# Two-layer graph neural network with edge messages, normalisation and adjacency propagation

A Trainium2 kernel in raw Bass, and a series of changes to it. Each change is traced through the code, then its result is given.

The kernel runs 64 graphs through a first layer, two graphs per loop trip with the first and last pair unrolled, and splits each graph into 48 units. For every unit PE writes edge pre-activations into one of four `d_bank` tensors, ACT (even units) or DVE (odd units) turns them into indicators, and PE contracts these four units later. Pool, SP and ACT meanwhile prepare the operands of the next graph in buffers chosen by parity, and DVE normalises the layer output of the previous one. After the loop, statistics over all graphs are folded into the second layer's weights, and PE, ACT, DVE and Pool process eight groups of eight graphs. All order between engines comes from explicit semaphores with running counts.

## The inputs

The reference program's inputs, by name, type and shape:

~~~text
x: float32 [64, 128, 64]
adj: float32 [64, 128, 128]
L0_gnn_W1: float32 [128, 192]
L0_gnn_b1: float32 [192]
L0_gnn_W2: float32 [192, 64]
L0_gnn_b2: float32 [64]
L1_gnn_gamma: float32 [64]
L1_gnn_beta: float32 [64]
L1_gnn_W: float32 [64, 64]
L1_gnn_b: float32 [64]
~~~

## The kernel

This version passes the check below. Parts that the changes do not touch are left out, as marked.

~~~python
import concourse.bass as bass
from concourse import mybir
from contextlib import ExitStack
def gnn_kernel(nc, x, adj, W1, b1, W2, b2, gamma, beta, W, bvec, out):
    f32, bf16 = mybir.dt.float32, mybir.dt.bfloat16
    ALU, ACT, AX = mybir.AluOpType, mybir.ActivationFunctionType, mybir.AxisListType
    NB, N, F = x.shape
    H = W1.shape[1]
    EPS = 1e-5
    HU = 4
    UNITS = H // HU
    SETS = 8
    C1, HQ = 3, 2
    HH = H // 2
    HALF_UNITS = UNITS // 2
    PARTS = 3
    PROWS, QROWS = PARTS, PARTS * HU
    QP0 = PROWS * SETS
    BANKS = 4
    LAG = 4
    RING = 4
    BIG = float(2 ** 60)
    PAIRS = NB // 2
    EU = UNITS // 2
    WLOADS, QSTORES = SETS, C1
    assert UNITS == SETS * C1 * HQ and N == 128 and 2 * F == 128
    ctx = ExitStack()
    with ctx:
        def sb(name, shape, dt=f32):
            return ctx.enter_context(nc.sbuf_tensor(name, shape, dt))
        def sem(name):
            return ctx.enter_context(nc.semaphore(name))
        GB = 8
        GROUPS = NB // GB
# ... lines 35 to 39 left out
        at_less = sb("at_less", [128, N])
        x_all = sb("x_all", [128, NB, F])
        x1t_all = sb("x1t_all", [128, PAIRS, N])
        a_in = [sb(f"a_in{i}", [128, N]) for i in range(2)]
# ... lines 44 to 48 left out
        ind_v = [sb(f"ind_v{i}", [128, HU * N], bf16) for i in range(RING)]
        mask = [sb(f"mask{i}", [128, N], bf16) for i in range(2)]
        nmask = [sb(f"nmask{i}", [128, N], bf16) for i in range(2)]
        sums = [sb(f"sums{i}", [128, 2, PARTS + 1, HH]) for i in range(2)]
        hm = sb("hm", [128, 2, HH])
        hm_t = sb("hm_t", [HH, 2, N])
        d_now = [sb(f"d_now{i}", [128, 1]) for i in range(2)]
        rs_now = [sb(f"rs_now{i}", [128, 1]) for i in range(2)]
        x1 = sb("x1", [128, 2, F])
        ln_stats = sb("ln_stats", [128, 6])
        ln_mv = sb("ln_mv", [128, 2])
        ln_var = sb("ln_var", [128, 1])
        ln_rstd = sb("ln_rstd", [128, 1])
        eps = sb("eps", [128, GB])
        half_down = sb("half_down", [128, GB])
        ident = sb("ident", [128, 128])
        neg_big = sb("neg_big", [128, 128], bf16)
        pat_w = sb("pat_w", [128, SETS])
        pat_m = sb("pat_m", [128, HU])
        ones = sb("ones", [1, 128])
        w_raw = sb("w_raw", [128, 2, H])
        w_sign = sb("w_sign", [128, 2, H])
        w_diff = sb("w_diff", [128, 2, H])
# ... lines 72 to 80 left out
        w2_sb = sb("w2_sb", [HH, 2, F])
        lw = sb("lw", [128, F])
        lb_row = sb("lb_row", [1, F])
        gb = sb("gb", [128, 2])
        havg = sb("havg", [128, 128])
        hdif = sb("hdif", [128, 128])
# ... lines 87 to 102 left out
        d_bank = [ctx.enter_context(nc.psum_tensor(f"d_bank{i}", [128, 512], f32)) for i in range(BANKS)]
        s_bank = [ctx.enter_context(nc.psum_tensor(f"s_bank{i}", [128, 512], f32)) for i in range(2)]
        bx = ctx.enter_context(nc.psum_tensor("bx", [128, 512], f32))
        by = ctx.enter_context(nc.psum_tensor("by", [128, 512], f32))
        x_bank = [d_bank[0], d_bank[1], s_bank[0], s_bank[1]]
        a_bank = [d_bank[2], d_bank[3], bx, by]
        q_dram = [nc.dram_tensor(f"q_scratch{i}", (SETS, HU, PARTS, C1, HQ * N), f32, kind="Internal").ap()
                  for i in range(2)]
        p_dram = [nc.dram_tensor(f"p_scratch{i}", (PARTS, HH, HQ * N), f32, kind="Internal").ap()
                  for i in range(2)]
        w1_in, w2_in, b_in, l1_in, x_all_in = (sem(n) for n in ("w1_in", "w2_in", "b_in", "l1_in", "x_all_in"))
        a_loaded, x_loaded = [sem(f"a_loaded{i}") for i in range(2)], sem("x_loaded")
        pool_step, dve_step, act_setup = sem("pool_step"), sem("dve_step"), sem("act_setup")
        pats_ready, ident_ready, weights_ready = sem("pats_ready"), sem("ident_ready"), sem("weights_ready")
        bias_psum, bias_ready, qn_ones = sem("bias_psum"), sem("bias_ready"), sem("qn_ones")
        bias_t_psum, bias_t_ready = sem("bias_t_psum"), sem("bias_t_ready")
        wq_init = [sem(f"wq_init{i}") for i in range(2)]
        mv_init = [sem(f"mv_init{i}") for i in range(2)]
        xt_psum, xt_copied = sem("xt_psum"), sem("xt_copied")
        at_psum, at_copied = sem("at_psum"), sem("at_copied")
        t_psum, t_copied, tq_split, tp_split = (sem(n) for n in ("t_psum", "t_copied", "tq_split", "tp_split"))
        pq_psum, pq_copied, q_split = sem("pq_psum"), sem("pq_copied"), sem("q_split")
        q_stored, p_stored = sem("q_stored"), sem("p_stored")
        wq_loaded, mv_loaded = sem("wq_loaded"), sem("mv_loaded")
        d_done, masks_made = sem("d_done"), sem("masks_made")
        d_for_act, d_for_dve = sem("d_for_act"), sem("d_for_dve")
        act_ind, dve_ind, contracted = sem("act_ind"), sem("dve_ind"), sem("contracted")
        s_copied, hm_step, hm_ready = sem("s_copied"), sem("hm_step"), sem("hm_ready")
        hmt_psum, hmt_copied, l0_psum, l0_added = (sem(n) for n in ("hmt_psum", "hmt_copied", "l0_psum", "l0_added"))
        ln_step, x1_ready, x1_kept = sem("ln_step"), sem("x1_ready"), sem("x1_kept")
        x1t_psum, x1t_copied = sem("x1t_psum"), sem("x1t_copied")
        t_step, q_step, pow_consts = sem("t_step"), sem("q_step"), sem("pow_consts")
        var_ready, rstd_step, rstd_ready = sem("var_ready"), sem("rstd_step"), sem("rstd_ready")
        bn_var, bn_rstd = sem("bn_var"), sem("bn_rstd")
        stats_made, bn_ready, bn_comb, wbn_ready, e_psum = sem("stats_made"), sem("bn_ready"), sem("bn_comb"), sem("wbn_ready"), sem("e_psum")
        shift_ready, e_ready = sem("shift_ready"), sem("e_ready")
        rs_ready, less_ready, at_scaled = sem("rs_ready"), sem("less_ready"), sem("at_scaled")
        nsd_made = sem("nsd_made")
        xw_psum, xe_ready, ax_psum = sem("xw_psum"), sem("xe_ready"), sem("ax_psum")
        zz_ready, zl_ready = sem("zz_ready"), sem("zl_ready")
        y2_ready, g_mv_ready = sem("y2_ready"), sem("g_mv_ready")
        g_step, g_ready, yf_ready = sem("g_step"), sem("g_ready"), sem("yf_ready")
        out_stored = sem("out_stored")
        block = ctx.enter_context(nc.Block())
        def hi(ap):
            return ap.bitcast(bf16)
        def graphs(eng, program):
            program(0, 0, True, False)
            program(1, 1, False, False)
            with eng.Fori(1, PAIRS - 1) as pair:
                program(2 * pair, 0, False, False)
                program(2 * pair + 1, 1, False, False)
            program(NB - 2, 0, False, False, True)
            program(NB - 1, 1, False, True, True)
        @block.sync
        def _(sp):
# ... lines 159 to 167 left out
            def value(v):
                if isinstance(v, int):
                    return v
                reg = sp.alloc_register()
                sp.reg_mov(reg, v)
                return sp.snap(reg, donate=True)
            def counts(n):
                return {"parts": value(n + 1), "wq_before": value(16 * WLOADS * (n - 1)),
                        "mv_before": value(16 * (n - 1)), "d_before": value(EU * (n - 1)),
                        "q_stored": value(16 * QSTORES * (n + 1)), "p_stored": value(16 * (n + 1))}
            def operands(cnt, par, first_use):
                sp.wait_ge(tq_split, cnt["parts"])
                if not first_use:
                    sp.wait_ge(wq_loaded, cnt["wq_before"])
                    sp.wait_ge(mv_loaded, cnt["mv_before"])
                for c1 in range(C1):
                    sp.dma_start(q_dram[par][:, :, :, c1].rearrange("s h i k -> (s h) i k"),
                                 tparts[par][c1:HH:C1, :, 1].rearrange("p i q k -> p i (q k)")).then_inc(q_stored, 16)
                sp.wait_ge(tp_split, cnt["parts"])
                sp.dma_start(p_dram[par].rearrange("i t k -> t i k"),
                             tparts[par][:, :, 0].rearrange("p i q k -> p i (q k)")).then_inc(p_stored, 16)
                if first_use:
                    sp.wait_ge(wq_init[par], C1)
                    sp.wait_ge(mv_init[par], 1)
                else:
                    sp.wait_ge(d_for_dve, cnt["d_before"])
                sp.wait_ge(q_stored, cnt["q_stored"])
                for s in range(SETS):
                    sp.dma_start(wq[par][QP0 + s:QP0 + SETS * QROWS:SETS, :, s].rearrange("r c q k -> r c (q k)"),
                                 q_dram[par][s].rearrange("h i c k -> (h i) c k")).then_inc(wq_loaded, 16)
                sp.wait_ge(p_stored, cnt["p_stored"])
                sp.dma_start(mv[par][0:QP0].rearrange("p h c q k -> p (h c q k)"),
                             p_dram[par].rearrange("i (s m) k -> (i s) (m k)", s=SETS)).then_inc(mv_loaded, 16)
            operands(counts(0), 0, True)
            sp.dma_start(x_all[:, :, :], x.rearrange("b j f -> j b f")).then_inc(x_all_in, 16)
            for i in range(2):
                rows = slice(F * i, F * i + F)
                sp.dma_start(lw[rows], W).then_inc(l1_in, 16)
                sp.dma_start(gb[rows, 0:1], gamma.rearrange("(c a) -> c a", a=1)).then_inc(l1_in, 16)
                sp.dma_start(gb[rows, 1:2], beta.rearrange("(c a) -> c a", a=1)).then_inc(l1_in, 16)
            sp.dma_start(lb_row[:, :], bvec.rearrange("(a h) -> a h", a=1)).then_inc(l1_in, 16)
            def graph(b, par, first, last, last_pair=False):
                ahead, done, pairs_done = value(b + 2), value(b + 1), value(b // 2 + 1)
                cnt = counts(b + 1)
                if not last_pair:
                    sp.wait_ge(at_psum, done)
                    sp.wait_ge(d_done, done)
                    sp.dma_start(a_in[par][:, :], adj[bass.ds(ahead, 1)].rearrange("a j k -> (a j) k"))\
                        .then_inc(a_loaded[par], 16)
                if par == 0 and not last_pair:
                    sp.wait_ge(xt_psum, pairs_done)
                    sp.dma_start(x_in[:, :, :], x[bass.ds(ahead, 2)].rearrange("b j f -> j b f"))\
                        .then_inc(x_loaded, 16)
                if not last:
                    operands(cnt, 1 - par, first)
            graphs(sp, graph)
            for g in range(GROUPS):
                sp.wait_ge(yf_ready, g + 1)
                sp.dma_start(out[GB * g:GB * g + GB].rearrange("b j o -> j b o"), x_all[:, GB * g:GB * g + GB])\
                    .then_inc(out_stored, 16)
            sp.wait_ge(out_stored, 16 * GROUPS)
        @block.gpsimd
        def _(pool):
            steps = [0]
            def link(ins):
                steps[0] += 1
                ins.then_inc(pool_step, 1)
                pool.wait_ge(pool_step, steps[0])
# ... lines 236 to 239 left out
            for i in range(PROWS):
                link(nc.gpsimd.affine_select(out=pat_w[:, :], in_=pat_w[:, :], compare_op=ALU.not_equal, fill=1.0,
                                             base=-SETS * i, pattern=[[-1, SETS]], channel_multiplier=1))
            rows = SETS * PARTS
            link(nc.gpsimd.memset(pat_m[:, :], 1.0))
            link(nc.gpsimd.affine_select(out=pat_m[:, :], in_=pat_m[:, :], compare_op=ALU.is_ge, fill=0.0,
                                         base=-QP0, pattern=[[-rows, HU]], channel_multiplier=1))
            nc.gpsimd.affine_select(out=pat_m[:, :], in_=pat_m[:, :], compare_op=ALU.is_ge, fill=0.0,
                                    base=QP0 + rows - 1, pattern=[[rows, HU]], channel_multiplier=-1)\
                .then_inc(pats_ready, 1)
            for i in range(2):
# ... lines 251 to 253 left out
            def split_t(n, par):
                for t in (1, 0):
                    pool.wait_ge(t_copied, 2 * n + 2 - t)
                    for i in range(1, PARTS):
                        part = tparts[par][:, i, t].rearrange("p q k -> p (q k)")
                        before = tparts[par][:, i - 1, t].rearrange("p q k -> p (q k)")
                        if i == 2:
                            pool.wait_ge(t_step, 2 * n + (1 if t else 2))
                        nc.gpsimd.tensor_tensor(part, before, hi(before)[:, 1::2], ALU.subtract)\
                            .then_inc(t_step if i == 1 else tq_split if t else tp_split, 1)
            def split_q(n, par):
                pool.wait_ge(pq_copied, n + 1)
                nc.gpsimd.tensor_tensor(pn[par][:, :], pn[par][:, :], b1_all[:, :], ALU.add).then_inc(q_step, 1)
                for i in range(1, PARTS):
                    t = qn[par]
                    if i == 2:
                        pool.wait_ge(q_step, 2 * n + 2)
                    nc.gpsimd.tensor_tensor(t[:, i], t[:, i - 1], hi(t[:, i - 1])[:, 1::2], ALU.subtract)\
                        .then_inc(q_step if i == 1 else q_split, 1)
            def degree_power(n, par):
                pool.wait_ge(d_done, n + 1)
                nc.gpsimd.tensor_tensor(rs_now[par][:, :], d_now[par][:, :], half_down[:, 0:1], ALU.pow)\
                    .then_inc(rs_ready, 1)
            def subtract_identity(n):
                pool.wait_ge(at_copied, n + 1)
                if not (isinstance(n, int) and n == 0):
                    pool.wait_ge(at_scaled, n)
                nc.gpsimd.tensor_tensor(at_less[:, :], at_raw[:, :], ident[:, :], ALU.subtract)\
                    .then_inc(less_ready, 1)
            def finish_hm(o, par, first):
# ... lines 284 to 286 left out
                nc.gpsimd.tensor_tensor(hm[:, :, :], pn[par][:, :].rearrange("p (t h) -> p t h", t=2),
                                        sums[par][:, :, PARTS], ALU.mult).then_inc(hm_step, 1)
                for i in range(PARTS):
                    pool.wait_ge(hm_step, PARTS * o + i + 1)
                    nc.gpsimd.tensor_tensor(hm[:, :, :], hm[:, :, :], sums[par][:, :, i], ALU.subtract)\
                        .then_inc(hm_ready if i == PARTS - 1 else hm_step, 1)
            def rstd(o):
                pool.wait_ge(var_ready, o + 1)
                nc.gpsimd.tensor_tensor(ln_var[:, :], ln_mv[:, 1:2], eps[:, 0:1], ALU.add).then_inc(rstd_step, 1)
                pool.wait_ge(rstd_step, o + 1)
                nc.gpsimd.tensor_tensor(ln_rstd[:, :], ln_var[:, :], half_down[:, 0:1], ALU.pow)\
                    .then_inc(rstd_ready, 1)
            split_t(0, 0)
            pool.wait_ge(pow_consts, 2)
# ... lines 301 to 303 left out
            split_q(0, 0)
            def graph(b, par, first, last, last_pair=False):
                if not last:
                    split_t(b + 1, 1 - par)
                    degree_power(b + 1, 1 - par)
                if not first:
                    finish_hm(b - 1, 1 - par, isinstance(b, int) and b == 1)
                if not last:
                    subtract_identity(b + 1)
                if not first:
                    rstd(b - 1)
                if not last:
                    split_q(b + 1, 1 - par)
                if par == 0 and not first:
                    keep_x1(b)
            def keep_x1(b):
                pool.wait_ge(x1_ready, b)
                pool_copy = nc.gpsimd.tensor_copy(x_all[:, bass.ds(b - 2, 2)], x1[:, :, :])
                pool_copy.then_inc(x1_kept, 1)
# ... lines 323 to 328 left out
            def add_x(g):
                pool.wait_ge(zl_ready, g + 1)
                if g == 0:
                    pool.wait_ge(x1_kept, PAIRS)
                nc.gpsimd.tensor_tensor(x_all[:, GB * g:GB * g + GB], zz[g], x_all[:, GB * g:GB * g + GB], ALU.add)\
                    .then_inc(y2_ready, 1)
# ... lines 335 to 350 left out
        def _(act):
            def fill_mv(i):
                nc.scalar.activation(mv[i][:, :, :, :, :].rearrange("p h c q k -> p h (c q k)"),
                                     pat_m[:, :].unsqueeze(2).broadcast_to([128, HU, C1 * HQ * N]), ACT.Copy)\
                    .then_inc(mv_init[i], 1)
            def fill_wq(i, c):
                nc.scalar.activation(wq[i][:, c].rearrange("p s q k -> p s (q k)"),
                                     pat_w[:, :].unsqueeze(2).broadcast_to([128, SETS, HQ * N]), ACT.Copy)\
                    .then_inc(wq_init[i], 1)
            def copy_xt(pair):
                act.wait_ge(xt_psum, pair + 1)
                nc.scalar.activation(xt[:, :], by[:, 0:N], ACT.Copy).then_inc(xt_copied, 1)
            def copy_t_q(n, par, first_use):
                act.wait_ge(t_psum, n + 1)
                if not first_use:
                    act.wait_ge(q_stored, 16 * QSTORES * (n - 1))
                    act.wait_ge(p_stored, 16 * (n - 1))
                nc.scalar.activation(tparts[par][:, 0, 1].rearrange("p q k -> p (q k)"),
                                     bx[0:HH, HQ * N:2 * HQ * N], ACT.Copy).then_inc(t_copied, 1)
            def copy_t_p(par):
                for q in range(HQ):
                    ins = nc.scalar.activation(tparts[par][:, 0, 0, q], bx[0:HH, N * q:N * q + N], ACT.Identity,
                                               bias=b1t_all[:, q:q + 1])
                ins.then_inc(t_copied, 1)
            def copy_at(n, first_use):
                act.wait_ge(at_psum, n + 1)
                if not first_use:
                    act.wait_ge(masks_made, n)
                    act.wait_ge(less_ready, n)
                nc.scalar.activation(at_raw[:, :], by[:, 0:N], ACT.Copy).then_inc(at_copied, 1)
            def scale_at(n, par):
                act.wait_ge(less_ready, n + 1)
                act.wait_ge(rs_ready, n + 1)
                nc.scalar.activation(at_all[:, bass.ds(n, 1)].rearrange("p a k -> p (a k)"), at_less[:, :],
                                     ACT.Identity, scale=rs_now[par][:, 0:1]).then_inc(at_scaled, 1)
            def copy_pq(n, par, first_use):
                act.wait_ge(pq_psum, n + 1)
                if not first_use:
                    act.wait_ge(contracted, UNITS * (n - 1))
                    act.wait_ge(hm_ready, n - 1)
                nc.scalar.activation(pn[par][:, :], bx[:, 0:H], ACT.Copy)
                nc.scalar.activation(qn[par][:, 0], bx[:, H:2 * H], ACT.Copy).then_inc(pq_copied, 1)
            def copy_sums(b, par, half, first_use):
                act.wait_ge(contracted, UNITS * b + HALF_UNITS * (half + 1))
                if not first_use and half == 0:
                    act.wait_ge(hm_ready, b - 1)
                nc.scalar.activation(sums[par][:, half].rearrange("p i h -> p (i h)"),
                                     s_bank[half][:, 0:(PARTS + 1) * HH], ACT.Copy).then_inc(s_copied, 1)
            def copy_hmt(o, first_use):
                act.wait_ge(hmt_psum, o + 1)
                if not first_use:
                    act.wait_ge(l0_psum, o)
                nc.scalar.activation(hm_t[:, :, :].rearrange("p t k -> p (t k)"), by[0:HH, 0:2 * N], ACT.Copy)\
                    .then_inc(hmt_copied, 1)
            def copy_x1t(pair):
                act.wait_ge(x1t_psum, pair + 1)
                nc.scalar.activation(x1t_all[:, bass.ds(pair, 1)].rearrange("p a k -> p (a k)"), by[:, 0:N], ACT.Copy)\
                    .then_inc(x1t_copied, 1)
# ... lines 409 to 412 left out
            fill_wq(0, 1)
            act.wait_ge(bias_t_ready, 1)
            copy_t_q(0, 0, True)
            copy_t_p(0)
# ... lines 417 to 421 left out
            def graph(b, par, first, last, last_pair=False):
                for v in range(EU):
                    act.wait_ge(d_for_act, EU * b + v + 1)
                    if not (first and v < RING):
                        act.wait_ge(contracted, UNITS * b + 2 * (v - RING) + 1)
                    nc.scalar.activation(ind_a[v % RING][:, :], d_bank[2 * v % BANKS][:, :], ACT.Sigmoid, scale=BIG)\
                        .then_inc(act_ind, 1)
                    if v == 0 and not last:
                        copy_t_q(b + 1, 1 - par, first)
                    if v == 1 and not last:
                        copy_t_p(1 - par)
                    if v == 3 and not first:
                        copy_sums(b - 1, 1 - par, 1, True)
                    if v == 5 and not last:
                        copy_at(b + 1, False)
                    if v == 9 and first:
                        scale_at(0, 0)
                    if v == 21 and not last:
                        scale_at(b + 1, 1 - par)
                    if v == 11 and not first:
                        copy_hmt(b - 1, isinstance(b, int) and b == 1)
                    if v == 14:
                        copy_sums(b, par, 0, isinstance(b, int) and b < 2)
                    if v == 17 and not last:
                        copy_pq(b + 1, 1 - par, first)
                    if v == 19 and par == 0 and not last_pair:
                        copy_xt(b // 2 + 1)
                    if v == 23 and par == 0 and not first:
                        copy_x1t(b // 2 - 1)
# ... lines 451 to 454 left out
            def copy_xe(g):
                act.wait_ge(xw_psum, g + 1)
                nc.scalar.activation(xe[g].rearrange("p b f -> p (b f)"), x_bank[g % 4][:, :], ACT.Copy)\
                    .then_inc(xe_ready, 1)
            def normalise(g):
                act.wait_ge(g_ready, g + 1)
                for k in range(GB):
                    y = x_all[:, GB * g + k]
                    ins = nc.scalar.activation(y, y, ACT.Identity, bias=g_shift[g % 2][:, k:k + 1],
                                               scale=g_scale[g % 2][:, k:k + 1])
                ins.then_inc(yf_ready, 1)
            AHEAD = 5
# ... lines 467 to 473 left out
        def _(dve):
            steps = [0]
            def link(ins):
                steps[0] += 1
                ins.then_inc(dve_step, 1)
                dve.wait_ge(dve_step, steps[0])
# ... lines 480 to 485 left out
            dve.wait_ge(ident_ready, 1)
            nc.vector.tensor_scalar(neg_big[:, :], ident[:, :], -BIG, None, ALU.mult)
            dve.wait_ge(w1_in, 32)
            nc.vector.tensor_tensor(w_sign[:, 0], w_raw[:, 0], w_raw[:, 1], ALU.add)
            link(nc.vector.tensor_scalar(w_sign[:, 1], w_raw[:, 1], -1.0, None, ALU.mult))
            dve.wait_ge(b_in, 32)
            nc.vector.tensor_copy(w_diff[:, :, :], w_sign[:, :, :])
            link(nc.vector.tensor_copy(b1_diff[:, :], b1_row[:, :]))
            def even_units(ap, a, b):
                return ap.rearrange("p (v k h) -> p v k h", k=2, h=HU)[:, a:b, 0]
            for dst, src in ((w_diff[:, 0], w_sign[:, 0]), (w_diff[:, 1], w_sign[:, 1]),
                             (b1_diff[:, :], b1_row[:, :])):
                ins = nc.vector.tensor_tensor(even_units(dst, BANKS // 2, EU), even_units(src, BANKS // 2, EU),
                                              even_units(src, 0, EU - BANKS // 2), ALU.subtract)
            link(ins)
            def reorder(dst, src):
                for q in range(HQ):
                    ins = nc.vector.tensor_copy(
                        dst[:, q].rearrange("p (m c) -> p c m", c=C1),
                        src.rearrange("p (c q m) -> p c q m", c=C1, q=HQ)[:, :, q])
                return ins
            def weights(i):
                rows = slice(F * i, F * i + F)
                for t in range(2):
                    reorder(w_t[i][rows, t], w_diff[rows, t])
                nc.vector.tensor_copy(w_nat[i][rows, 0], w_sign[rows, 0])
                return nc.vector.tensor_copy(w_nat[i][rows, 1], w_raw[rows, 1])
            def fill_wq(i, c):
                dve.wait_ge(pats_ready, 1)
                nc.vector.tensor_copy(wq[i][:, c].rearrange("p s q k -> p s (q k)"),
                                      pat_w[:, :].unsqueeze(2).broadcast_to([128, SETS, HQ * N]))\
                    .then_inc(wq_init[i], 1)
            reorder(b1_t[:, :, :], b1_diff[:, :])
            weights(0).then_inc(weights_ready, 1)
            dve.wait_ge(bias_t_psum, 1)
            nc.vector.tensor_copy(b1t_all[:, :], s_bank[1][0:HH, 0:HQ]).then_inc(bias_t_ready, 1)
            fill_wq(0, 0)
            dve.wait_ge(bias_psum, 1)
            nc.vector.tensor_copy(b1_all[:, :], s_bank[0][:, 0:H])
            link(nc.vector.tensor_copy(b2_parts[:, 0], s_bank[0][:, H:H + F]))
            link(nc.vector.tensor_tensor(b2_parts[:, 1], b2_parts[:, 0], hi(b2_parts[:, 0])[:, 1::2], ALU.subtract))
            nc.vector.tensor_tensor(b2_parts[:, 2], b2_parts[:, 1], hi(b2_parts[:, 1])[:, 1::2], ALU.subtract)\
                .then_inc(bias_ready, 1)
            def degree(n, par):
                dve.wait_ge(a_loaded[par], 16 * (n // 2 + 1))
                nc.vector.tensor_reduce(d_now[par][:, :], a_in[par][:, :], AX.X, ALU.add).then_inc(d_done, 1)
            def make_masks(n, par):
                dve.wait_ge(at_copied, n + 1)
                at = at_raw[:, :]
                nc.vector.tensor_scalar(mask[par][:, :], at, 0.0, None, ALU.is_gt)
                nc.vector.tensor_scalar(nmask[par][:, :], at, 0.0, None, ALU.is_le).then_inc(masks_made, 1)
            def negative_root(n, par):
                dve.wait_ge(rs_ready, n + 1)
                nc.vector.scalar_tensor_tensor(out=nsd_all[:, bass.ds(n, 1)], in0=d_now[par][:, :], scalar=-1.0,
                                               in1=rs_now[par][:, :], op0=ALU.mult, op1=ALU.mult)\
                    .then_inc(nsd_made, 1)
            def norm_step(o, par, k):
                xo = x_all[:, bass.ds(o, 1)].rearrange("p a f -> p (a f)")
                if k == 0:
                    dve.wait_ge(l0_psum, o + 1)
                    if isinstance(o, int) and o == 0:
                        dve.wait_ge(x_all_in, 16)
                    if par == 0 and not (isinstance(o, int) and o == 0):
                        dve.wait_ge(x1_kept, o // 2)
                        dve.wait_ge(x1t_psum, o // 2)
                    nc.vector.tensor_tensor(x1[:, par], xo, bx[:, 0:F], ALU.add).then_inc(l0_added, 1)
                elif k == 1:
                    dve.wait_ge(l0_added, o + 1)
                    nc.vector.bn_stats(ln_stats[:, :], x1[:, par]).then_inc(ln_step, 1)
                elif k == 2:
                    nc.vector.bn_aggr(ln_mv[:, :], ln_stats[:, :]).then_inc(var_ready, 1)
                elif k == 3:
                    dve.wait_ge(rstd_ready, o + 1)
                    nc.vector.tensor_scalar(x1[:, par], x1[:, par], ln_mv[:, 0:1], ln_rstd[:, 0:1],
                                            ALU.subtract, ALU.mult).then_inc(x1_ready, 1)
            degree(0, 0)
            make_masks(0, 0)
            weights(1).then_inc(weights_ready, 1)
            negative_root(0, 0)
            for c in range(C1 - 1):
                fill_wq(1, c)
            def graph(b, par, first, last, last_pair=False):
                for w in range(EU):
                    if w == 16 and not first:
                        dve.wait_ge(ln_step, b)
                    dve.wait_ge(d_for_dve, EU * b + w + 1)
                    if not (first and w < RING):
                        dve.wait_ge(contracted, UNITS * b + 2 * (w - RING) + 2)
                    nc.vector.scalar_tensor_tensor(
                        out=ind_v[w % RING][:, :].rearrange("p (h k) -> p h k", k=N),
                        in0=d_bank[(2 * w + 1) % BANKS][:, :].rearrange("p (h k) -> p h k", k=N), scalar=0.0,
                        in1=mask[par][:, :].unsqueeze(1).broadcast_to([128, HU, N]),
                        op0=ALU.is_gt, op1=ALU.mult).then_inc(dve_ind, 1)
                    if w == 2 and not last:
                        degree(b + 1, 1 - par)
                    if w in (14, 15, 16, 19) and not first:
                        norm_step(b - 1, 1 - par, min(w - 14, 3))
                    if w == 18 and not last:
                        make_masks(b + 1, 1 - par)
                    if w == 21 and not last:
                        negative_root(b + 1, 1 - par)
                    if last_pair and w % 6 == 5 and (w // 6 < 3 or last):
                        chunk_stats(4 * par + w // 6 - par)
            def chunk_stats(i):
                w = PAIRS * N // 8
                dve.wait_ge(x1t_copied, (i + 1) * PAIRS // 8)
                nc.vector.bn_stats(bn_st[:, i], x1t_all[:, :, :].rearrange("p a k -> p (a k)")[:, w * i:w * i + w])\
                    .then_inc(stats_made, 1)
            graphs(dve, graph)
            link(nc.vector.memset(havg[:, :], 0.0))
            link(nc.vector.memset(hdif[:, :], 0.0))
            for i in range(2):
                for j in range(2):
                    r, c = slice(F * i, F * i + F), slice(F * j, F * j + F)
                    src = ident[r, r]
                    link(nc.vector.tensor_scalar(havg[r, c], src, 0.5, None, ALU.mult))
                    link(nc.vector.tensor_scalar(hdif[r, c], src, -0.5 if i else 0.5, None, ALU.mult))
            for k in range(4):
                if k == 2:
                    dve.wait_ge(ln_step, NB)
                norm_step(NB - 1, 1, k)
            chunk_stats(7)
            dve.wait_ge(stats_made, 8)
            nc.vector.bn_aggr(bn_mv[:, :], bn_st[:, :, :].rearrange("p a b -> p (a b)")).then_inc(bn_ready, 1)
            dve.wait_ge(bn_comb, 1)
            link(nc.vector.tensor_copy(bn[:, 0:3], bx[:, 0:3]))
            link(nc.vector.tensor_tensor(bn[:, 3:4], bn[:, 2:3], bn[:, 2:3], ALU.mult))
            nc.vector.tensor_scalar(bn[:, 3:4], bn[:, 3:4], bn[:, 1:2], EPS, ALU.add, ALU.add).then_inc(bn_var, 1)
            dve.wait_ge(bn_rstd, 1)
            dve.wait_ge(l1_in, 112)
            link(nc.vector.tensor_tensor(bn[:, 5:6], bn[:, 4:5], gb[:, 0:1], ALU.mult))
            for i in range(2):
                r = slice(F * i, F * i + F)
                ins = nc.vector.tensor_scalar(w_bn[r, i], lw[r], bn[r, 5:6], None, ALU.mult)
            ins.then_inc(wbn_ready, 1)
            link(nc.vector.tensor_tensor(bn[:, 6:7], bn[:, 0:1], bn[:, 5:6], ALU.mult))
            link(nc.vector.tensor_tensor(bn[:, 7:8], gb[:, 1:2], bn[:, 6:7], ALU.subtract))
            nc.vector.tensor_copy(shift[:, :], bn[0:F, 7:8].broadcast_to([F, PARTS])).then_inc(shift_ready, 1)
            dve.wait_ge(e_psum, 1)
            link(nc.vector.tensor_copy(e_parts[:, 0], by[0:PARTS, 0:F]))
            for i in range(1, PARTS):
                link(nc.vector.tensor_tensor(e_parts[:, i], e_parts[:, i - 1], hi(e_parts[:, i - 1])[:, 1::2],
                                             ALU.subtract))
            link(nc.vector.tensor_scalar(e_sel[:, :], e_parts[:, 0], ident[0:PARTS, 0:1], None, ALU.mult))
            for i in range(1, PARTS):
                ins = nc.vector.scalar_tensor_tensor(out=e_sel[:, :], in0=e_parts[:, i], scalar=ident[0:PARTS, i:i + 1],
                                                     in1=e_sel[:, :], op0=ALU.mult, op1=ALU.add)
                if i < PARTS - 1:
                    link(ins)
            ins.then_inc(e_ready, 1)
            def grouped(bank):
                return bank[:, :].rearrange("p (b f) -> p b f", f=F)
            def scale_ax(g):
                dve.wait_ge(ax_psum, g + 1)
                if g == 0:
                    dve.wait_ge(nsd_made, NB)
                nc.vector.tensor_tensor(zz[g], grouped(a_bank[g % 4]),
                                        nsd_all[:, GB * g:GB * g + GB].unsqueeze(2).broadcast_to([128, GB, F]),
                                        ALU.mult).then_inc(zz_ready, 1)
            def leaky(g):
                dve.wait_ge(zz_ready, g + 1)
                nc.vector.scalar_tensor_tensor(out=zz[g], in0=zz[g], scalar=0.01, in1=zz[g],
                                               op0=ALU.mult, op1=ALU.max).then_inc(zl_ready, 1)
            def stats(g):
                i = g % 2
# ... lines 651 to 659 left out
                nc.vector.tensor_scalar(g_mv[i][:, :, 0], g_mv[i][:, :, 0], -1.0, None, ALU.mult)
                nc.vector.tensor_scalar(g_mv[i][:, :, 1], g_mv[i][:, :, 1], EPS, None, ALU.add).then_inc(g_mv_ready, 1)
            for g in range(GROUPS + 1):
                if g < GROUPS:
# ... lines 664 to 668 left out
        def _(pe):
            def transpose_xt(pair):
                pe.wait_ge(x_loaded, 16 * (pair + 1))
                nc.tensor.transpose(by[:, 0:N], x_in[:, :, :].rearrange("p b f -> p (b f)"), ident[:, :])\
                    .then_inc(xt_psum, 1)
            def transpose_at(n, par):
                pe.wait_ge(a_loaded[par], 16 * (n // 2 + 1))
                nc.tensor.transpose(by[:, 0:N], a_in[par][:, :], ident[:, :]).then_inc(at_psum, 1)
            def project_t(n, par):
                for t in range(2):
                    for q in range(HQ):
                        k = (HQ * t + q) * N
                        ins = nc.tensor.matmul(bx[0:HH, k:k + N], w_t[par][:, t, q], xt[:, :], start=True, stop=True)
                ins.then_inc(t_psum, 1)
            def project_pq(n, par):
                nc.tensor.matmul(bx[:, 0:2 * H], xt[:, :], w_nat[par][:, :, :].rearrange("p t h -> p (t h)"),
                                 start=True, stop=True).then_inc(pq_psum, 1)
            def transpose_hm(o):
                pe.wait_ge(hm_ready, o + 1)
                for t in range(2):
                    ins = nc.tensor.transpose(by[0:HH, N * t:N * t + N], hm[:, t], ident[:, :])
                ins.then_inc(hmt_psum, 1)
            def layer0(o, par):
                pe.wait_ge(hmt_copied, o + 1)
                for t in range(2):
                    nc.tensor.matmul(bx[:, 0:F], hm_t[:, t], w2_sb[:, t], start=(t == 0), stop=False)
                for i in range(PARTS):
                    ins = nc.tensor.matmul(bx[:, 0:F], mask[par][:, :], hi(b2_parts[:, i])[:, 1::2],
                                           start=False, stop=(i == PARTS - 1))
                ins.then_inc(l0_psum, 1)
            def transpose_x1(pair):
                pe.wait_ge(x1_ready, 2 * pair + 2)
                nc.tensor.transpose(by[:, 0:N], x1[:, :, :].rearrange("p b f -> p (b f)"), ident[:, :])\
                    .then_inc(x1t_psum, 1)
# ... lines 703 to 730 left out
            transpose_at(0, 0)
            pe.wait_ge(weights_ready, 1)
            for q in range(HQ):
                ins = nc.tensor.matmul(s_bank[1][0:HH, q:q + 1], b1_t[:, q], ones[:, 0:1], start=True, stop=True)
            ins.then_inc(bias_t_psum, 1)
            project_t(0, 0)
            nc.tensor.matmul(s_bank[0][:, 0:H], ones[:, :], b1_row[:, :], start=True, stop=True)
# ... lines 738 to 742 left out
            pe.wait_ge(w2_in, 16)
            pe.wait_ge(weights_ready, 2)
            pe.wait_ge(bias_ready, 1)
            def graph(b, par, first, last, last_pair=False):
                for u in range(UNITS):
                    if u == 0 and not last:
# ... lines 749 to 768 left out
                    if u == 28 and not first:
# ... lines 770 to 773 left out
                        layer0(b - 1, 1 - par)
                    if u == 34 and not last:
                        if first:
                            pe.wait_ge(t_copied, 2 * b + 4)
# ... lines 778 to 792 left out
                    if u == 0:
                        pe.wait_ge(wq_loaded, 16 * WLOADS * (b + 1))
                        pe.wait_ge(mv_loaded, 16 * (b + 1))
                        pe.wait_ge(masks_made, b + 1)
                    if not (first and u < BANKS):
                        pe.wait_ge(dve_ind if u % 2 else act_ind, EU * b + u // 2 - 1)
# ... lines 799 to 805 left out
                    if u >= LAG:
                        contract(u - LAG, par)
                    elif not first:
                        contract(UNITS + u - LAG, 1 - par)
            graphs(pe, graph)
# ... lines 811 to 821 left out
            nc.tensor.matmul(bx[:, 2:3], hdif[:, :], bn_mv[:, 0:1], start=True, stop=True).then_inc(bn_comb, 1)
            def project_x(g):
                if g >= 4:
                    pe.wait_ge(xe_ready, g - 3)
                for k in range(GB // 2):
                    nc.tensor.matmul(x_bank[g % 4][:, 2 * F * k:2 * F * k + 2 * F],
                                     x1t_all[:, GB // 2 * g + k], w_bn[:, :, :].rearrange("p a f -> p (a f)"),
                                     start=(k == 0), stop=False, skip_group_check=True)
            def add_e(g):
                nc.tensor.matmul(x_bank[g % 4][:, :].rearrange("p (b f) -> p b f", f=F), ones_bf[:, :],
                                 hi(e_sel[:, :])[:, 1::2].unsqueeze(1).broadcast_to([PARTS, GB, F]),
                                 start=False, stop=True, skip_group_check=True).then_inc(xw_psum, 1)
            pe.wait_ge(wbn_ready, 1)
            for g in range(2):
                project_x(g)
            pe.wait_ge(shift_ready, 1)
            nc.tensor.matmul(by[0:PARTS, 0:F], shift[:, :], lw[0:F], start=True, stop=False)
            nc.tensor.matmul(by[0:PARTS, 0:F], ones[:, 0:PARTS], lb_row[:, :], start=False, stop=True)\
                .then_inc(e_psum, 1)
            for g in range(2, 4):
                project_x(g)
            pe.wait_ge(e_ready, 1)
            for g in range(4):
                add_e(g)
            for g in range(GROUPS):
                if g == 0:
                    pe.wait_ge(at_scaled, NB)
                pe.wait_ge(xe_ready, g + 1)
                if g >= 4:
                    pe.wait_ge(zz_ready, g - 3)
                for k in range(GB):
                    ins = nc.tensor.matmul(a_bank[g % 4][:, F * k:F * k + F], at_all[:, GB * g + k],
                                           xe[g][:, k], start=True, stop=True)
                ins.then_inc(ax_psum, 1)
                if g + 4 < GROUPS:
                    project_x(g + 4)
                    add_e(g + 4)
_INS = ["x", "adj", "L0_gnn_W1", "L0_gnn_b1", "L0_gnn_W2", "L0_gnn_b2",
        "L1_gnn_gamma", "L1_gnn_beta", "L1_gnn_W", "L1_gnn_b"]
_OUTS = [((64, 128, 64), "float32")]
def kernel(**inputs):
# ... lines 863 to 868 left out
    for name in _INS:
        a = _np.ascontiguousarray(inputs[name])
        arrays[f"in_{name}_dram"] = a
        args.append(nc.dram_tensor(f"in_{name}_dram", a.shape, _mybir.dt.from_np(a.dtype), kind="ExternalInput").ap())
    for i, (shape, dtype) in enumerate(_OUTS):
        dt = _mybir.dt.from_np(_np.dtype(dtype))
        args.append(nc.dram_tensor(f"out_{i}_dram", shape, dt, kind="ExternalOutput").ap())
# ... lines 876 to 879 left out
~~~

## The check

Each version is built for the chip and then run in the instruction-level simulator with its race detector on. The run must end, and the outputs must be finite and agree with the reference within bounds. A version can fail by a data race (a PSUM bank conflict among them), a semaphore race, a deadlock, NaN or inf, wrong values, a read of memory that it has not written, or a refusal by the build. The simulator fills memory that was never written with NaN and refuses most reads of bytes that still belong to an earlier tile.

## Change 1, to the kernel above

~~~diff
--- before.py
+++ after.py
@@ -137,6 +137,7 @@
         stats_made, bn_ready, bn_comb, wbn_ready, e_psum = sem("stats_made"), sem("bn_ready"), sem("bn_comb"), sem("wbn_ready"), sem("e_psum")
         shift_ready, e_ready = sem("shift_ready"), sem("e_ready")
         rs_ready, less_ready, at_scaled = sem("rs_ready"), sem("less_ready"), sem("at_scaled")
+        nmask_made, ones_made, centred = sem("nmask_made"), sem("ones_made"), sem("centred")
         nsd_made = sem("nsd_made")
         xw_psum, xe_ready, ax_psum = sem("xw_psum"), sem("xe_ready"), sem("ax_psum")
         zz_ready, zl_ready = sem("zz_ready"), sem("zl_ready")
@@ -199,13 +200,6 @@
                 sp.dma_start(mv[par][0:QP0].rearrange("p h c q k -> p (h c q k)"),
                              p_dram[par].rearrange("i (s m) k -> (i s) (m k)", s=SETS)).then_inc(mv_loaded, 16)
             operands(counts(0), 0, True)
-            sp.dma_start(x_all[:, :, :], x.rearrange("b j f -> j b f")).then_inc(x_all_in, 16)
-            for i in range(2):
-                rows = slice(F * i, F * i + F)
-                sp.dma_start(lw[rows], W).then_inc(l1_in, 16)
-                sp.dma_start(gb[rows, 0:1], gamma.rearrange("(c a) -> c a", a=1)).then_inc(l1_in, 16)
-                sp.dma_start(gb[rows, 1:2], beta.rearrange("(c a) -> c a", a=1)).then_inc(l1_in, 16)
-            sp.dma_start(lb_row[:, :], bvec.rearrange("(a h) -> a h", a=1)).then_inc(l1_in, 16)
             def graph(b, par, first, last, last_pair=False):
                 ahead, done, pairs_done = value(b + 2), value(b + 1), value(b // 2 + 1)
                 cnt = counts(b + 1)
@@ -220,6 +214,14 @@
                         .then_inc(x_loaded, 16)
                 if not last:
                     operands(cnt, 1 - par, first)
+                if first:
+                    sp.dma_start(x_all[:, :, :], x.rearrange("b j f -> j b f")).then_inc(x_all_in, 16)
+                    for i in range(2):
+                        rows = slice(F * i, F * i + F)
+                        sp.dma_start(lw[rows], W).then_inc(l1_in, 16)
+                        sp.dma_start(gb[rows, 0:1], gamma.rearrange("(c a) -> c a", a=1)).then_inc(l1_in, 16)
+                        sp.dma_start(gb[rows, 1:2], beta.rearrange("(c a) -> c a", a=1)).then_inc(l1_in, 16)
+                    sp.dma_start(lb_row[:, :], bvec.rearrange("(a h) -> a h", a=1)).then_inc(l1_in, 16)
             graphs(sp, graph)
             for g in range(GROUPS):
                 sp.wait_ge(yf_ready, g + 1)
~~~

The change declares three semaphores that nothing uses and moves the SP loads of `x_all`, `lw`, `gb` and `lb_row` from before `graphs` to the end of the first `graph` call. Two things are to be checked: whether every wait SP passes before these loads can be met without `x_all_in` or `l1_in`, and whether every access to the loaded buffers is ordered after `x_all_in` or `l1_in`.

The moved loads follow `operands(cnt, 1 - par, first)` at `b == 0`, whose last DMA fills `mv[1]` and brings `mv_loaded` to 32. No wait stands between that DMA and the load of `x_all`. The wait for `x_all_in` sits in `norm_step` for `o == 0`, called at `b == 1` after the indicator of `w == 14`, which needs `d_for_dve` at 24 + 15 = 39. PE enters the units of `b == 1` behind `pe.wait_ge(mv_loaded, 16 * (b + 1))`, which is 32. DVE therefore reaches its wait only after SP has passed every wait that stands before these loads. `dve.wait_ge(l1_in, 112)` comes after `graphs`, so no circle forms.

`norm_step` reads `x_all` behind the full count of 16, and later steps follow on the same queue. `keep_x1` first writes `x_all` at `b == 2`, behind `x1_ready` 2, which DVE raises after that wait. Seven DMAs of 16 make `l1_in` exactly 112. DVE reads `gb` and `lw` after it, and PE reads `lw` and `lb_row` behind `shift_ready`, raised later on DVE. Every access is ordered.

Verdict: it passes the check.

Result: the version passed the check.

## Change 2, to the kernel above

~~~diff
--- before.py
+++ after.py
@@ -567,6 +567,8 @@
             def graph(b, par, first, last, last_pair=False):
                 for w in range(EU):
                     if w == 16 and not first:
+                        if not (isinstance(b, int) and b == 1):
+                            dve.wait_ge(x1_ready, b - 1)
                         dve.wait_ge(ln_step, b)
                     dve.wait_ge(d_for_dve, EU * b + w + 1)
                     if not (first and w < RING):
@@ -576,13 +578,13 @@
                         in0=d_bank[(2 * w + 1) % BANKS][:, :].rearrange("p (h k) -> p h k", k=N), scalar=0.0,
                         in1=mask[par][:, :].unsqueeze(1).broadcast_to([128, HU, N]),
                         op0=ALU.is_gt, op1=ALU.mult).then_inc(dve_ind, 1)
-                    if w == 2 and not last:
+                    if w == 0 and not last:
                         degree(b + 1, 1 - par)
-                    if w in (14, 15, 16, 19) and not first:
-                        norm_step(b - 1, 1 - par, min(w - 14, 3))
-                    if w == 18 and not last:
+                    if w in (14, 15, 16) and not first:
+                        norm_step(b - 1, 1 - par, w - 14)
+                    if w == 17 and not last:
                         make_masks(b + 1, 1 - par)
-                    if w == 21 and not last:
+                    if w == 11 and not last:
                         negative_root(b + 1, 1 - par)
                     if last_pair and w % 6 == 5 and (w // 6 < 3 or last):
                         chunk_stats(4 * par + w // 6 - par)
~~~

The change moves `degree`, `make_masks` and `negative_root` to earlier `w`, calls `norm_step` in `graph` for `k` 0 to 2 only, and adds a wait on `x1_ready` at `w == 16`. Two things are to be checked: whether `x1` is normalised and `x1_ready` raised to each count waited for, and whether `rs_ready` can reach the count `negative_root` needs at `w == 11` without later DVE work.

`norm_step` raises `x1_ready` in its `k == 3` branch, on the instruction that normalises `x1`. `graph` now calls it with `w - 14` for `w` of 14, 15 and 16, so `k` is 0, 1 or 2. The call with `k == 3` that remains is `norm_step(NB - 1, 1, k)`, behind `graphs`. The new wait is skipped at `b == 1`. At `b == 2`, `w == 16`, it asks for `x1_ready` 1 while the count is 0, and the increment lies further down DVE's own queue.

At `b == 2` Pool runs `degree_power(3, 1)` right after `split_t(3, 1)`, and `degree(3, 1)` at `w == 0` gives it `d_done` 4. `rs_ready` reaches 4 for `w == 11`, so that place holds.

DVE stops after 48 + 16 = 64 indicators. PE asks for `dve_ind` 48 + 18 - 1 = 65 at `u == 37` and stops, so ACT starves on `d_for_act`. Pool stands in `rstd(1)` on `var_ready` 2, which `k == 2` would raise after the blocked wait, ahead of its own `x1_ready` wait in `keep_x1(2)`. SP waits for Pool's `tq_split`. All engines are deadlocked.

Verdict: it deadlocks.

Result: the version deadlocked.

~~~text
DeadlockException: Deadlock detected!
simulate(): machine quiescent with 20 timeline(s) still parked — deadlock:
  core 0 I-1041: parked on SemWait { wait: SyncWait { sync_type: semaphore, id: 140, ant_name: Some("d_for_act"), wait_mode: sem_ge_reg, wait_value: None, wait_reg: Some("Activation_tmp_1037") }, receive_overhead_ns: 4 }
  core 0 I-1959: parked on SemWait { wait: SyncWait { sync_type: semaphore, id: 153, ant_name: Some("x1_ready"), wait_mode: sem_ge_reg, wait_value: None, wait_reg: Some("DVE_tmp_1941") }, receive_overhead_ns: 11 }
  core 0 I-253: parked on SemWait { wait: SyncWait { sync_type: semaphore, id: 129, ant_name: Some("tq_split"), wait_mode: sem_ge_reg, wait_value: None, wait_reg: Some("SP_reg_222") }, receive_overhead_ns: 0 }
[cut]
~~~

## Change 3, on top of change 1

This one passes the check and is taken as given; later changes start from it.

~~~diff
--- before.py
+++ after.py
@@ -137,7 +137,6 @@
         stats_made, bn_ready, bn_comb, wbn_ready, e_psum = sem("stats_made"), sem("bn_ready"), sem("bn_comb"), sem("wbn_ready"), sem("e_psum")
         shift_ready, e_ready = sem("shift_ready"), sem("e_ready")
         rs_ready, less_ready, at_scaled = sem("rs_ready"), sem("less_ready"), sem("at_scaled")
-        nmask_made, ones_made, centred = sem("nmask_made"), sem("ones_made"), sem("centred")
         nsd_made = sem("nsd_made")
         xw_psum, xe_ready, ax_psum = sem("xw_psum"), sem("xe_ready"), sem("ax_psum")
         zz_ready, zl_ready = sem("zz_ready"), sem("zl_ready")
@@ -432,9 +431,9 @@
                         copy_t_q(b + 1, 1 - par, first)
                     if v == 1 and not last:
                         copy_t_p(1 - par)
-                    if v == 3 and not first:
+                    if v == 4 and not first:
                         copy_sums(b - 1, 1 - par, 1, True)
-                    if v == 5 and not last:
+                    if v == 6 and not last:
                         copy_at(b + 1, False)
                     if v == 9 and first:
                         scale_at(0, 0)
@@ -578,13 +577,13 @@
                         in0=d_bank[(2 * w + 1) % BANKS][:, :].rearrange("p (h k) -> p h k", k=N), scalar=0.0,
                         in1=mask[par][:, :].unsqueeze(1).broadcast_to([128, HU, N]),
                         op0=ALU.is_gt, op1=ALU.mult).then_inc(dve_ind, 1)
-                    if w == 2 and not last:
+                    if w == 0 and not last:
                         degree(b + 1, 1 - par)
                     if w in (14, 15, 16, 19) and not first:
                         norm_step(b - 1, 1 - par, min(w - 14, 3))
-                    if w == 18 and not last:
+                    if w == 17 and not last:
                         make_masks(b + 1, 1 - par)
-                    if w == 21 and not last:
+                    if w == 11 and not last:
                         negative_root(b + 1, 1 - par)
                     if last_pair and w % 6 == 5 and (w // 6 < 3 or last):
                         chunk_stats(4 * par + w // 6 - par)
@@ -834,16 +833,17 @@
                                  hi(e_sel[:, :])[:, 1::2].unsqueeze(1).broadcast_to([PARTS, GB, F]),
                                  start=False, stop=True, skip_group_check=True).then_inc(xw_psum, 1)
             pe.wait_ge(wbn_ready, 1)
-            for g in range(2):
-                project_x(g)
+            project_x(0)
             pe.wait_ge(shift_ready, 1)
             nc.tensor.matmul(by[0:PARTS, 0:F], shift[:, :], lw[0:F], start=True, stop=False)
             nc.tensor.matmul(by[0:PARTS, 0:F], ones[:, 0:PARTS], lb_row[:, :], start=False, stop=True)\
                 .then_inc(e_psum, 1)
+            project_x(1)
+            pe.wait_ge(e_ready, 1)
+            for g in range(2):
+                add_e(g)
             for g in range(2, 4):
                 project_x(g)
-            pe.wait_ge(e_ready, 1)
-            for g in range(4):
                 add_e(g)
             for g in range(GROUPS):
                 if g == 0:
~~~

## Change 4, on top of change 3

~~~diff
--- before.py
+++ after.py
@@ -833,17 +833,16 @@
                                  hi(e_sel[:, :])[:, 1::2].unsqueeze(1).broadcast_to([PARTS, GB, F]),
                                  start=False, stop=True, skip_group_check=True).then_inc(xw_psum, 1)
             pe.wait_ge(wbn_ready, 1)
-            project_x(0)
+            for g in range(2):
+                project_x(g)
             pe.wait_ge(shift_ready, 1)
             nc.tensor.matmul(by[0:PARTS, 0:F], shift[:, :], lw[0:F], start=True, stop=False)
             nc.tensor.matmul(by[0:PARTS, 0:F], ones[:, 0:PARTS], lb_row[:, :], start=False, stop=True)\
                 .then_inc(e_psum, 1)
-            project_x(1)
-            pe.wait_ge(e_ready, 1)
-            for g in range(2):
-                add_e(g)
             for g in range(2, 4):
                 project_x(g)
+            pe.wait_ge(e_ready, 1)
+            for g in range(4):
                 add_e(g)
             for g in range(GROUPS):
                 if g == 0:
~~~

The change runs `project_x(0)` and `project_x(1)` before the `shift_ready` wait, `project_x(2)` and `project_x(3)` after `e_psum`, and all four `add_e` calls after the `e_ready` wait. Two things are to be checked: whether all four `x_bank` accumulations stay intact between `project_x(g)` and `add_e(g)`, and whether `e_ready` can be reached without any `add_e` or `xw_psum` increment having happened.

`x_bank` is `d_bank[0]`, `d_bank[1]`, `s_bank[0]` and `s_bank[1]`, each 512 fp32 columns, one 2 KiB bank. `project_x(g)` writes four blocks of 128 columns and starts with `start=(k == 0)`, and the Trainium skill's page "PSUM — Partial Sum Buffer" states that such a start clears written bits in its own bank only. Groups 0 to 3 thus open four accumulations in four banks without touching each other. Between them PE writes only `by`, another bank, and DVE's copy for `e_parts` reads `by`. `copy_xe(g)` waits for `xw_psum` `g + 1`, which `add_e` raises. Each `add_e(g)` therefore adds over all 512 columns to intact products.

PE raises `e_psum` with the second `by` matmul, before the `e_ready` wait. After `shift_ready`, DVE waits for `e_psum` 1 and then only for its own `dve_step` links while it builds `e_parts` and `e_sel`. Its last instruction raises `e_ready`. No `xw_psum` or `xe_ready` count enters that chain, so PE passes. The four `add_e` calls then raise `xw_psum` to 1, 2, 3 and 4 in group order, matching the waits of `copy_xe`.

Verdict: it passes the check.

Result: the version passed the check.
